# Adaptive-norm transformer block with softmax attention and ternary-weight feed-forward network

A Trainium2 kernel in raw Bass for eight cores, and a series of changes to it. Each change is traced through the code, then its result is given.

Each core processes one sample: it forms modulation vectors, writes the normalised, transposed input into `hA`, and runs 32 attention groups (8 head pairs by 4 query blocks) of 16 steps each. Across these steps the tensor engine emits scores and delayed value matmuls, while `run_jobs` slips in projection matmuls for later groups and `bg_tick` streams feed-forward weights through the four `stg` buffers to be averaged and rounded to ternary. Near the end `norm2_stages` reloads the attention result into `x2n`, which lies over `hA`, and quantises it for the gate and up matmuls in `emit_A`; `quant_stages` quantises their product for the down matmuls in `emit_C`. Each `Lane` is an engine with a completion counter, each `Flow` a DMA counter that rises by 16, and `need` places a wait on the consuming queue. Every token names work issued earlier in the program, so ordering depends on which token a buffer's next writer or reader holds.

## The inputs

The reference program's inputs, by name, type and shape, before any split over the cores:

~~~text
L0_attn_z: float32 [8, 2048, 1024]
L0_attn_W_qkv: float32 [3072, 1024]
L0_ffn_w_gate: float32 [4096, 1024]
L0_ffn_w_up: float32 [4096, 1024]
L0_ffn_w_down: float32 [1024, 4096]
L0_c: float32 [8, 1024]
L0_wmod: float32 [1024, 6144]
~~~

## The kernel

This version passes the check below.

~~~python
import numpy as np
import concourse.bass as bass
import concourse.mybir as mybir
from collections import deque
from concourse.bass_utils import run_bass_kernel_spmd
F32 = mybir.dt.float32
BF16 = mybir.dt.bfloat16
I32 = mybir.dt.int32
FP8 = mybir.dt.float8e4
AF = mybir.ActivationFunctionType
ALU = mybir.AluOpType
AX = mybir.AxisListType.X
D, T, NH, DH, NI = 1024, 2048, 16, 64, 4096
NP = NH // 2
NDB = D // 128
RND = 1.5 * 2.0 ** 23
EPS = 1e-5
ROOT = float(127 << 22)
TOP = 320.0
NPT = 8
class Lane:
    def __init__(self, nc, eng, name):
        self.e = eng
        self.sem = nc.alloc_semaphore("done_" + name)
        self.n = 0
        self.seen = {}
    def did(self, ins):
        ins.then_inc(self.sem, 1)
        self.n += 1
        return (self.sem, self.n)
    def need(self, *toks):
        for tok in toks:
            if tok is None:
                continue
            sem, val = tok
            if self.seen.get(id(sem), 0) < val:
                self.e.wait_ge(sem, val)
                self.seen[id(sem)] = val
class Flow:
    def __init__(self, nc, name):
        self.sem = nc.alloc_semaphore("dma_" + name)
        self.n = 0
    def go(self, lane, out, in_, **kw):
        lane.e.dma_start(out=out, in_=in_, **kw).then_inc(self.sem, 16)
        self.n += 16
        return (self.sem, self.n)
    def tok(self):
        return (self.sem, self.n) if self.n else None
def build_nc():
    nc = bass.Bass("TRN2", target_bir_lowering=False)
    PE, V = Lane(nc, nc.tensor, "pe"), Lane(nc, nc.vector, "dve")
    S, G = Lane(nc, nc.scalar, "act"), Lane(nc, nc.gpsimd, "pool")
    Y = Lane(nc, nc.sync, "sp")
    def din(name, shape, dt=F32):
        return nc.dram_tensor(name, shape, dt, kind="ExternalInput").ap()
    x_d = din("x", [T, D])
    xT_d = din("xT", [D, T])
    c_d = din("c", [1, D])
    wmod_d = din("wmodT", [6 * D, D])
    wqk_d = din("wqk", [NP * 128, 2048])
    wv_d = din("wv", [4 * 128, 2048])
    wg_d = din("wg", [128, 32768])
    wu_d = din("wu", [128, 32768])
    wd_d = din("wd", [128, 32768])
    identf_d = din("identf", [128, 128])
    onesf_d = din("onesf", [128, 128])
    onesb_d = din("onesb", [128, 128], BF16)
    bswap_d = din("bswap", [128, 128], BF16)
    cst_d = din("cst", [128, 4])
    x2_d = nc.dram_tensor("x2d", [4 * NP * 128, 512], F32, kind="Internal").ap()
    td_d = nc.dram_tensor("td", [128, 32768], FP8, kind="Internal").ap()
    out_d = nc.dram_tensor("outT", [D, T], F32, kind="ExternalOutput").ap()
    base = -(-nc.sbuf_base // 32) * 32
    KB = 1024
    def at(name, kb, shape, dt):
        return nc.alloc_sbuf_tensor_at(name, shape, dt, offset=base + int(kb * KB))[:]
    ident = at("ident", 0, [128, 128], F32)
    onesf = at("ones_f", 0.5, [128, 128], F32)
    onesb = at("ones_b", 1, [128, 128], BF16)
    bswap = at("b_swap", 1.25, [128, 128], BF16)
    cst = at("cst_s", 1.5, [128, 4], F32)
    modv = at("modv", 1.53125, [128, 48], F32)
    avec = at("avec", 1.71875, [128, 8], F32)
    bvec = at("bvec", 1.75, [128, 8], F32)
    gav = at("gav", 1.78125, [128, 8], F32)
    gbv = at("gbv", 1.8125, [128, 8], F32)
    gtmp = at("gtmp", 1.84375, [128, 16], F32)
    bns = at("bns", 1.90625, [128, 4 * 12], F32)
    bnm = at("bnm", 2.09375, [128, 8], F32)
    rstd = at("rstd", 2.125, [128, 8], F32)
    macc = at("macc", 206, [128, 96], F32)
    mstat = at("mstat", 2.34375, [128, 12], F32)
    nkm = at("nkm", 2.40625, [128, 16], F32)
    m1 = at("m1", 2.5625, [128, 16], F32)
    sc1 = at("sc1", 2.625, [128, 8], F32)
    sc2 = at("sc2", 2.65625, [128, 8], F32)
    o = 3
    tg = at("tg", o, [128, 32768], FP8)
    tu = at("tu", o + 32, [128, 32768], FP8)
    xin = [at("xin%d" % i, o + 4 * i, [128, 1024], F32) for i in range(8)]
    wm = [at("wm%d" % i, o + 32 + 4 * i, [128, 1024], F32) for i in range(6)]
    cB = at("cB", o + 56, [128, 1024], F32)
    mjunk = at("mjunk", o + 60, [128, 1024], F32)
    o = 67
    hA = at("hA", o, [128, NDB * T], BF16)
    o = 99
    Vt = [at("Vt%d" % i, o + 8 * i, [128, 32 * 128], BF16) for i in range(3)]
    Kz = [[at("Kz%d%d" % (i, h), o + 24 + 8 * i + 4 * h, [128, T], BF16) for h in range(2)]
          for i in range(2)]
    Qz = [[at("Qz%d%d" % (i, h), o + 40 + 2 * i + h, [128, 512], BF16) for h in range(2)]
          for i in range(3)]
    o = 145
    PT = [at("PT%d" % i, o + 2 * i, [128, 1024], BF16) for i in range(NPT)]
    o = 161
    wqk = [at("wqk%d" % i, o + 4 * i, [128, 2048], BF16) for i in range(2)]
    wv = at("wv", o + 8, [128, 2048], BF16)
    o = 173
    stg = [at("stg%d" % i, o + 4 * i, [128, 1024], F32) for i in range(4)]
    o = 189
    Rt = at("Rt", o, [128, 512], F32)
    Dt = at("Dt", o + 2, [128, 1024], F32)
    xr = [at("xr%d" % i, o + 6 + 2 * i, [128, 512], F32) for i in range(2)]
    sqn = [at("sqn%d" % i, o + 10 + i, [128, 512], BF16) for i in range(2)]
    yrt = at("yrt", o + 12, [128, 512], F32)
    tdo = [at("tdo%d" % i, o + 14 + i, [128, 1024], FP8) for i in range(2)]
    Dc = at("Dc", o + 16, [128, 32], F32)
    o = 67
    x2n = at("x2n", o, [128, 2048], F32)
    lb = [at("lb%d" % i, o + 8 + i, [128, 512], BF16) for i in range(2)]
    lq = [at("lq%d" % i, o + 10 + i, [128, 512], BF16) for i in range(2)]
    hq = [at("hq%d" % i, o + 12 + 4 * i, [128, 2048], BF16) for i in range(2)]
    lmu = at("lmu", o + 20, [128, 256], F32)
    lvr = at("lvr", o + 21, [128, 256], F32)
    lrs = at("lrs", o + 22, [128, 256], F32)
    alB = [at("alB%d" % i, o + 23 + i, [128, 256], F32) for i in range(2)]
    dg1 = at("dg1", o + 25, [128, 512], F32)
    lam = at("lam", o + 27, [128, 256], F32)
    s2B = at("s2B", o + 28, [128, 256], F32)
    gmB = [at("gmB%d" % i, o + 29 + i, [128, 256], F32) for i in range(2)]
    gup = [at("gup%d" % i, 99 + 32 * i, [128, 32 * 256], F32) for i in range(2)]
    gq = [at("gq%d" % i, 99 + 32 * i, [128, 16 * 1024], BF16) for i in range(2)]
    o = 163
    sg = [at("sg%d" % i, o + 2 * i, [128, 512], F32) for i in range(2)]
    o = 189
    vq = [at("vq%d" % i, o + 2 * i, [128, 512], F32) for i in range(2)]
    mab = at("mab", o + 4, [128, 4 * 256], F32)
    dg2 = at("dg2", o + 8, [128, 512], F32)
    mab1 = at("mab1", o + 10, [128, 256], F32)
    o = 167
    dt8 = [at("dt8%d" % i, o + 4 * i, [128, 4096], FP8) for i in range(3)]
    xo = [at("xo%d" % i, o + 12 + 2 * i, [128, 512], F32) for i in range(3)]
    ot = [at("ot%d" % i, o + 18 + 2 * i, [128, 512], F32) for i in range(2)]
    psS = nc.alloc_psum_tensor("psS", [128, 2048], F32)[:]
    psV = nc.alloc_psum_tensor("psV", [128, 1024], F32)[:]
    psA, psD = psV[:, 0:512], psV[:, 512:1024]
    psP = nc.alloc_psum_tensor("psP", [128, 1024], F32)[:]
    def bankS(i):
        return psS[:, i * 512:(i + 1) * 512]
    def bankP(i):
        return psP[:, i * 512:(i + 1) * 512]
    blk = nc.Block()
    blk.__enter__()
    f_c = Flow(nc, "const")
    for dst, src in [(cst, cst_d), (ident, identf_d), (onesf, onesf_d), (onesb, onesb_d),
                     (bswap, bswap_d)]:
        f_c.go(Y, dst, src)
    t_const = f_c.go(Y, cB, bass.AP(c_d.tensor, 0, [[0, 128], [1, D]]))
    for lane in (V, S, PE, G):
        lane.need(t_const)
    t_silc = S.did(S.e.activation(cB, cB, AF.Silu))
    f_wm = [Flow(nc, "wm%d" % i) for i in range(6)]
    wm_free = [None] * 6
    wm_tok = {}
    modt = {}
    def mod_load(k):
        b = k % 6
        Y.need(wm_free[b])
        wm_tok[k] = f_wm[b].go(Y, wm[b], wmod_d[k * 128:(k + 1) * 128, :])
    mj = {"t": None}
    def mod_dot(k):
        b = k % 6
        V.need(wm_tok[k], t_silc, mj["t"])
        t = V.did(V.e.scalar_tensor_tensor(mjunk, wm[b], 1.0, cB, ALU.mult, ALU.mult,
                                           accum_out=modv[:, k:k + 1]))
        mj["t"] = wm_free[b] = modt[k] = t
    def gate_vec(dst, col):
        src = modv[:, col:col + 8]
        tq, uq = gtmp[:, 0:8], gtmp[:, 8:16]
        V.need(modt[col + 7], gate_vec_t[0])
        a = V.did(V.e.tensor_scalar(tq, src, 0.25, None, ALU.max))
        b = V.did(V.e.tensor_scalar(uq, src, -0.25, None, ALU.min))
        c_ = V.did(V.e.tensor_scalar(dst, src, 0.0, None, ALU.is_ge))
        V.need(b)
        d_ = V.did(V.e.tensor_sub(tq, tq, uq))
        V.need(d_)
        e_ = V.did(V.e.tensor_mul(dst, dst, tq))
        V.need(e_)
        gate_vec_t[0] = V.did(V.e.tensor_add(dst, dst, uq))
        return gate_vec_t[0]
    gate_vec_t = [None]
    p_free = [None, None]
    p_next = [0]
    p_one = [False]
    def take_bank(b=None):
        if b is None:
            b = 1 if p_one[0] else p_next[0] % 2
            p_next[0] += 1
        PE.need(p_free[b])
        return b
    jobs = deque()
    job_state = {"cur": None, "due": 0.0}
    def job(n, needs, mm, after, cost):
        jobs.append((n, needs, mm, after))
        job_state["due"] += cost
    def run_jobs(budget):
        used = 0.0
        while used < budget:
            if job_state["cur"] is None:
                if not jobs:
                    return used
                n, needs, mm, after = jobs.popleft()
                needs()
                job_state["cur"] = [n, 0, mm, after, take_bank()]
            cur = job_state["cur"]
            ins, cost = cur[2](cur[1], bankP(cur[4]))
            cur[1] += 1
            used += cost
            job_state["due"] -= cost
            if cur[1] == cur[0]:
                tok = PE.did(ins)
                p_free[cur[4]] = cur[3](bankP(cur[4]), tok)
                job_state["cur"] = None
        return used
    f_wqk = [Flow(nc, "wqk%d" % i) for i in range(2)]
    f_wv = Flow(nc, "wv")
    wqk_tok, wv_tok = {}, {}
    wqk_free, wv_free = [None, None], [None]
    def load_wqk(c):
        G.need(wqk_free[c % 2])
        wqk_tok[c] = f_wqk[c % 2].go(G, wqk[c % 2], wqk_d[c * 128:(c + 1) * 128, :])
    def load_wv(p):
        G.need(wv_free[0])
        wv_tok[p] = f_wv.go(G, wv, wv_d[p * 128:(p + 1) * 128, :])
    exp_tok, s_tok, av_tok = {}, {}, {}
    k_tok, q_tok, v_tok = {}, {}, {}
    sq_free = [None, None]
    sq_n = [0]
    km_tok = {}
    def half(hd):
        return slice(64 * hd, 64 * hd + 64)
    def job_qk(c, w, n):
        wt = wqk[c % 2]
        if w:
            dst = [Kz[c % 2][h][half(h), n * 512:(n + 1) * 512] for h in range(2)]
            reader = s_tok.get((c - 2) * 64 + 63)
        else:
            dst = [Qz[(4 * c + n) % 3][h][half(h), :] for h in range(2)]
            reader = s_tok.get((4 * c + n - 3) * 16 + 15)
        sb = sq_n[0] % 2
        sq_n[0] += 1
        st = {}
        def needs():
            PE.need(wqk_tok[c])
        def mm(i, bank):
            return PE.e.matmul(bank, wt[:, (w * 8 + i) * 128:(w * 8 + i + 1) * 128],
                               hA[:, i * T + n * 512:i * T + (n + 1) * 512],
                               start=(i == 0), stop=(i == 7)), 1.0
        def after(bank, tok):
            wqk_free[c % 2] = tok
            V.need(tok, reader)
            V.did(V.e.tensor_copy(dst[0], bank[half(0), :]))
            t = V.did(V.e.tensor_copy(dst[1], bank[half(1), :]))
            if w:
                k_tok[(c, n)] = t
            else:
                st["q"] = t
            S.need(t, sq_free[sb])
            st["sq"] = S.did(S.e.activation(sqn[sb], bank, AF.Square))
            return st["sq"]
        job(8, needs, mm, after, 8.0)
        def needs_n():
            PE.need(st["sq"])
        def mm_n(i, bank):
            return PE.e.matmul(bank, bswap, sqn[sb], start=True, stop=True), 1.0
        def after_n(bank, tok):
            sq_free[sb] = tok
            V.need(tok)
            if w:
                t = V.did(V.e.reduce_max(nkm[:, n:n + 1], bank, axis=AX))
                if n == 3:
                    V.need(t)
                    a = V.did(V.e.reduce_max(nkm[:, 4:5], nkm[:, 0:4], axis=AX))
                    V.need(a)
                    a = V.did(V.e.tensor_scalar(nkm[:, 5:6].bitcast(I32),
                                                nkm[:, 4:5].bitcast(I32), 0.5, ROOT,
                                                ALU.mult, ALU.add))
                    V.need(a)
                    km_tok[c] = V.did(V.e.tensor_scalar(nkm[:, 6 + c % 2:7 + c % 2], nkm[:, 5:6],
                                                        -1.0, None, ALU.mult))
                return t
            t = V.did(V.e.tensor_scalar(yrt.bitcast(I32), bank.bitcast(I32), 0.5, ROOT,
                                        ALU.mult, ALU.add))
            V.need(t, km_tok[c])
            col = nkm[:, 6 + c % 2:7 + c % 2]
            qz = Qz[(4 * c + n) % 3]
            V.did(V.e.tensor_scalar(qz[0][64:65, :], yrt[64:65, :], col[64:65, :], TOP,
                                    ALU.mult, ALU.add))
            q_tok[(c, n)] = V.did(V.e.tensor_scalar(qz[1][0:1, :], yrt[0:1, :], col[0:1, :], TOP,
                                                    ALU.mult, ALU.add))
            return t
        return lambda: job(1, needs_n, mm_n, after_n, 1.0)
    def job_v(p, u):
        def needs():
            PE.need(wv_tok[p])
        def mm(i, bank):
            k, db = i // 8, i % 8
            kt = 2 * u + k
            return PE.e.matmul(bank[:, k * 256:(k + 1) * 256],
                               hA[:, db * T + kt * 128:db * T + (kt + 1) * 128],
                               wv[:, db * 256:(db + 1) * 256],
                               start=(db == 0), stop=(db == 7)), 0.5
        def after(bank, tok):
            wv_free[0] = tok
            for j in range(2):
                c = 2 * p + j
                V.need(tok, av_tok.get((c - 3) * 64 + 63), ones_tok)
                dst = Vt[c % 3][:, u * 512:(u + 1) * 512].rearrange(
                    "p (k h e) -> p k h e", k=2, h=2)[:, :, :, 0:64]
                src = bank.rearrange("p (k j h e) -> p k j h e", k=2, j=2, h=2)[:, :, j, :, :]
                t = V.did(V.e.tensor_copy(dst, src))
                v_tok[(c, u)] = t
            return t
        job(16, needs, mm, after, 8.0)
    for i in range(3):
        G.did(G.e.memset(Vt[i], 1.0))
    for i in range(3):
        for h in range(2):
            G.did(G.e.memset(Qz[i][h], 0.0))
    for i in range(2):
        for h in range(2):
            ones_tok = G.did(G.e.memset(Kz[i][h], 0.0))
            G.need(ones_tok)
            row = 64 * (1 - h)
            ones_tok = G.did(G.e.memset(Kz[i][h][row:row + 1, :], 1.0))
            G.need(ones_tok)
    V.need(ones_tok)
    PE.need(ones_tok)
    load_wqk(0)
    load_wv(0)
    load_wqk(1)
    f_x = [Flow(nc, "x%d" % i) for i in range(8)]
    x_tok, x_free = {}, [None] * 8
    def x_load(t):
        Y.need(x_free[t % 8])
        x_tok[t] = f_x[t % 8].go(Y, xin[t % 8], x_d[t * 128:(t + 1) * 128, :])
    for k in range(6):
        mod_load(k)
    for t in range(4):
        x_load(t)
    for k in range(6, 16):
        mod_dot(k - 6)
        mod_load(k)
    for k in range(10, 16):
        mod_dot(k)
    V.need(modt[15])
    t_avec = V.did(V.e.tensor_scalar(avec, modv[:, 8:16], 1.0, None, ALU.add))
    for t in range(4, 8):
        x_load(t)
    bankS_free = [None] * 4
    bns_t = [None]
    for n in range(4):
        xt = []
        for i in range(4):
            t = n * 4 + i
            xs = xin[t % 8]
            V.need(x_tok[t], bns_t[0])
            V.e.bn_stats(bns[:, i * 12:i * 12 + 6], xs[:, 0:512])
            a = V.did(V.e.bn_stats(bns[:, i * 12 + 6:i * 12 + 12], xs[:, 512:1024]))
            V.need(a)
            xt.append(V.did(V.e.bn_aggr(bnm[:, 2 * i:2 * i + 2], bns[:, i * 12:i * 12 + 12])))
        bns_t[0] = xt[3]
        S.need(xt[3])
        var4 = bass.AP(bnm.tensor, 1, [[8, 128], [2, 4]])
        sd = S.did(S.e.activation(rstd[:, 0:4], var4, AF.Sqrt, bias=cst[:, 0:1]))
        V.need(sd)
        rs = V.did(V.e.reciprocal(rstd[:, 4:8], rstd[:, 0:4]))
        V.need(rs)
        for i in range(4):
            t = n * 4 + i
            xt[i] = V.did(V.e.tensor_scalar(xin[t % 8], xin[t % 8], bnm[:, 2 * i:2 * i + 1],
                                            rstd[:, 4 + i:5 + i], ALU.subtract, ALU.mult))
        PE.need(xt[3])
        last = [None, None]
        for db in range(8):
            b = db % 4
            PE.need(bankS_free[b])
            for i in range(4):
                t = n * 4 + i
                ins = PE.e.transpose(bankS(b)[:, i * 128:(i + 1) * 128],
                                     xin[t % 8][:, db * 128:(db + 1) * 128], ident)
            tp = PE.did(ins)
            dst = hA[:, db * T + n * 512:db * T + (n + 1) * 512]
            if db % 2:
                S.need(tp, t_avec)
                bankS_free[b] = last[0] = S.did(S.e.activation(
                    dst, bankS(b), AF.Identity, scale=avec[:, db:db + 1], bias=modv[:, db:db + 1]))
            else:
                V.need(tp, t_avec)
                bankS_free[b] = last[1] = V.did(V.e.tensor_scalar(
                    dst, bankS(b), avec[:, db:db + 1], modv[:, db:db + 1], ALU.mult, ALU.add))
        for i in range(4):
            x_free[(n * 4 + i) % 8] = tp
        if n < 2:
            for i in range(4):
                x_load(8 + n * 4 + i)
        if n == 0:
            for k in range(16, 22):
                mod_load(k)
        PE.need(last[0], last[1])
        norm_k = job_qk(0, 1, n)
        job_v(0, 2 * n)
        norm_k()
        job_v(0, 2 * n + 1)
        run_jobs(1e9)
    job_qk(0, 0, 0)()
    run_jobs(1e9)
    f_st = [Flow(nc, "stg%d" % i) for i in range(4)]
    st_free = [None] * 4
    st_n = [0]
    tern_tok = {}
    mean_tok = [None, None, None]
    p1_last = [None]
    f_td = [Flow(nc, "tdo%d" % i) for i in range(2)]
    bg = deque()
    def piece_mean(m, k):
        src = (wg_d, wu_d, wd_d)[m]
        st = {}
        def load():
            b = st["b"] = st_n[0] % 4
            st_n[0] += 1
            Y.need(st_free[b])
            st["t"] = f_st[b].go(Y, stg[b], src[:, k * 1024:(k + 1) * 1024])
        def red():
            b = st["b"]
            V.need(st["t"])
            st_free[b] = mean_tok[m] = V.did(V.e.reduce_sum(
                macc[:, m * 32 + k:m * 32 + k + 1], stg[b], axis=AX, apply_absolute_value=True))
        return load, [red]
    def piece_tern(m, k):
        src = (wg_d, wu_d, wd_d)[m]
        st = {}
        def load():
            b = st["b"] = st_n[0] % 4
            st_n[0] += 1
            Y.need(st_free[b])
            st["t"] = f_st[b].go(Y, stg[b], src[:, k * 1024:(k + 1) * 1024])
        def p1():
            b = st["b"]
            G.need(st["t"], scale_tok[m])
            t = G.did(G.e.tensor_scalar(stg[b], stg[b], mstat[:, 4 * m + 1:4 * m + 2], RND,
                                        ALU.mult, ALU.add))
            G.need(t)
            st["p1"] = G.did(G.e.tensor_scalar(stg[b], stg[b], RND + 1.0, RND - 1.0,
                                               ALU.min, ALU.max))
        def p2():
            b = st["b"]
            if m < 2:
                dst = (tg, tu)[m][:, k * 1024:(k + 1) * 1024]
            else:
                dst = tdo[k % 2]
                V.need(f_td[k % 2].tok())
            V.need(st["p1"])
            if m == 0:
                V.need(x_free[7])
            t = V.did(V.e.tensor_scalar(dst, stg[b], -RND, None, ALU.add, saturate=False))
            st_free[b] = tern_tok[(m, k)] = t
            if m == 2:
                Y.need(t)
                f_td[k % 2].go(Y, td_d[:, k * 1024:(k + 1) * 1024], tdo[k % 2])
        return load, [p1, p2]
    scale_tok = [None, None, None]
    def job_scale(m):
        ms = mstat[:, 4 * m:4 * m + 4]
        def needs():
            V.need(mean_tok[m])
            t = V.did(V.e.reduce_sum(ms[:, 2:3], macc[:, m * 32:(m + 1) * 32], axis=AX))
            PE.need(t)
        def mm(i, bank):
            return PE.e.matmul(bank[:, 0:1], onesf, ms[:, 2:3], start=True, stop=True), 0.5
        def after(bank, tok):
            V.need(tok)
            t = V.did(V.e.tensor_scalar(ms[:, 0:1], bank[:, 0:1], 1.0 / (NI * D), 1e-5,
                                        ALU.mult, ALU.max))
            V.need(t)
            scale_tok[m] = V.did(V.e.reciprocal(ms[:, 1:2], ms[:, 0:1]))
            return t
        jobs.appendleft((1, needs, mm, after))
        job_state["due"] += 0.5
    def piece_mod(k):
        return (lambda: mod_load(k)), [lambda: mod_dot(k)]
    def vec_b():
        V.need(modt[39])
        vb_tok[0] = V.did(V.e.tensor_scalar(bvec, modv[:, 32:40], 1.0, None, ALU.add))
    vb_tok = [None]
    gv_tok = {}
    for m in range(2):
        for k in range(32):
            bg.append(piece_mean(m, k))
    bg.append((lambda: None, [lambda: job_scale(0)]))
    for k in range(24, 48):
        bg.append(piece_mod(k))
    bg.append((lambda: job_scale(1), [vec_b]))
    for m in range(2):
        for k in range(32):
            bg.append(piece_tern(m, k))
    for k in range(32):
        bg.append(piece_mean(2, k))
    bg.append((lambda: None, [lambda: job_scale(2)]))
    for k in range(32):
        bg.append(piece_tern(2, k))
    later = deque()
    def bg_tick(step, start=None):
        for _ in range(len(later)):
            when, part = later.popleft()
            if when <= step:
                part()
            else:
                later.append((when, part))
        if start and bg:
            load, parts = bg.popleft()
            load()
            for i, part in enumerate(parts):
                later.append((step + start + 3 * i, part))
    f_xr = [Flow(nc, "xr%d" % i) for i in range(2)]
    f_x2 = [Flow(nc, "x2s%d" % i) for i in range(2)]
    xr_tok = {}
    x2_tok = {}
    av_free = [None]
    den_free = [None]
    s_free = [None, None]
    def load_xr(g):
        c, q = g // 4, g % 4
        b = g % 2
        Y.need(f_x2[b].tok())
        xr_tok[g] = f_xr[b].go(Y, xr[b], xT_d[c * 128:(c + 1) * 128, q * 512:(q + 1) * 512])
    def emit_scores(s):
        g, kt = s // 16, s % 16
        c, q = g // 4, g % 4
        b = s % 2
        PE.need(s_free[b], k_tok[(c, kt // 4)], q_tok[(c, q)])
        for hd in range(2):
            ins = PE.e.matmul(bankS(2 * b + hd), Kz[c % 2][hd][:, kt * 128:(kt + 1) * 128],
                              Qz[g % 3][hd], start=True, stop=True)
        s_tok[s] = PE.did(ins)
    def emit_exp(s):
        b = s % 2
        S.need(s_tok[s], av_tok.get(s - NPT))
        exp_tok[s] = s_free[b] = S.did(S.e.activation(
            PT[s % NPT], psS[:, b * 1024:(b + 1) * 1024], AF.Exp, scale=0.125))
    def emit_av(s):
        g, kt = s // 16, s % 16
        c = g // 4
        if kt == 0:
            PE.need(av_free[0], den_free[0])
        PE.need(exp_tok[s], v_tok[(c, kt // 2)])
        for hd in range(2):
            vo = (kt * 2 + hd) * 128
            ins = PE.e.matmul((psA, psD)[hd], Vt[c % 3][:, vo:vo + 128],
                              PT[s % NPT][:, hd * 512:(hd + 1) * 512],
                              start=(kt == 0), stop=(kt == 15))
        av_tok[s] = PE.did(ins)
        if kt == 15:
            finish_group(g)
    def finish_group(g):
        c, q = g // 4, g % 4
        b = g % 2
        lo, hi = slice(0, 64), slice(64, 128)
        V.need(av_tok[g * 16 + 15])
        t = V.did(V.e.transpose(Dt[hi, :], psV[hi, :]))
        V.need(t)
        t = V.did(V.e.reciprocal(Dc[hi, :], Dt[hi, :].rearrange("p (j i) -> p j i", i=32)[:, :, 0]))
        V.need(t)
        t = V.did(V.e.transpose(Dt[hi, :].rearrange("p (j i) -> p j i", i=32),
                                Dc[hi, :].unsqueeze(2).broadcast_to([64, 32, 32])))
        V.need(t)
        V.did(V.e.tensor_tensor(Rt[lo, :], psA[lo, :], Dt[hi, 0:512], ALU.mult))
        t = V.did(V.e.tensor_tensor(Rt[hi, :], psD[lo, :], Dt[hi, 512:1024], ALU.mult))
        av_free[0] = den_free[0] = t
        V.need(t, xr_tok[g], gv_tok["a"])
        t = V.did(V.e.scalar_tensor_tensor(xr[b], Rt, gav[:, c:c + 1], xr[b], ALU.mult, ALU.add))
        Y.need(t)
        x2_tok[(c, q)] = f_x2[b].go(Y, x2_d[(q * NP + c) * 128:(q * NP + c + 1) * 128, :], xr[b])
        if g + 2 < 32:
            load_xr(g + 2)
    f_x2n = Flow(nc, "x2n")
    hq_tok, hq_free = {}, [None, None]
    al_tok = {}
    ln = {"x2n_free": None, "lb": [None, None], "lq": [None, None], "lam": None, "dg1": None}
    al_free = [None, None]
    def bc3(ap2, rep):
        return ap2.unsqueeze(1).broadcast_to([128, rep, ap2.shape[1]])
    def norm2_stages(g):
        q, off = g // 2, (g % 2) * 256
        st = {}
        x3 = x2n.rearrange("p (c t) -> p c t", c=8)
        def load():
            for c in range(NP):
                Y.need(x2_tok[(c, q)])
            Y.need(ln["x2n_free"], wqk_free[0], wqk_free[1])
            src = bass.AP(x2_d.tensor, q * NP * 128 * 512 + off,
                          [[512, 128], [128 * 512, NP], [1, 256]])
            st["x"] = f_x2n.go(Y, x3, src)
        def cast(j):
            def f():
                b = j % 2
                S.need(st["x"], ln["lb"][b], ln["lq"][b])
                S.e.activation(lb[b], x2n[:, j * 512:(j + 1) * 512], AF.Copy)
                st["c%d" % j] = S.did(S.e.activation(lq[b], x2n[:, j * 512:(j + 1) * 512],
                                                     AF.Square))
            return f
        def stat(j):
            def f():
                b = j % 2
                if j == 0:
                    st["b"] = take_bank(0)
                bank = bankP(st["b"])
                PE.need(st["c%d" % j])
                for k in range(2):
                    PE.e.matmul(bank[:, 0:256], onesb, lb[b][:, k * 256:(k + 1) * 256],
                                start=(j == 0 and k == 0), stop=False)
                for k in range(2):
                    ins = PE.e.matmul(bank[:, 256:512], onesb, lq[b][:, k * 256:(k + 1) * 256],
                                      start=False, stop=(j == 3 and k == 1))
                ln["lb"][b] = ln["lq"][b] = st["mm"] = PE.did(ins)
            return f
        def var():
            bank = bankP(st["b"])
            V.need(st["mm"])
            t = V.did(V.e.tensor_scalar(lmu, bank[:, 0:256], 1.0 / D, None, ALU.mult))
            V.need(t)
            t = V.did(V.e.tensor_mul(lrs, lmu, lmu))
            V.need(t)
            t = V.did(V.e.scalar_tensor_tensor(lvr, bank[:, 256:512], 1.0 / D, lrs,
                                               ALU.mult, ALU.subtract))
            p_free[st["b"]] = t
            S.need(t)
            st["sd"] = S.did(S.e.activation(lvr, lvr, AF.Sqrt, bias=cst[:, 0:1]))
        def apply1():
            V.need(st["sd"])
            t = V.did(V.e.reciprocal(lrs, lvr))
            V.need(t)
            a = V.did(V.e.tensor_mul(lmu, lmu, lrs))
            t = V.did(V.e.tensor_tensor(x3, x3, bc3(lrs, 8), ALU.mult))
            V.need(a, t)
            st["n"] = V.did(V.e.tensor_tensor(x3, x3, bc3(lmu, 8), ALU.subtract))
        def affine():
            S.need(st["n"], vb_tok[0])
            for c in range(8):
                sl = x2n[:, c * 256:(c + 1) * 256]
                t = S.did(S.e.activation(sl, sl, AF.Identity, scale=bvec[:, c:c + 1],
                                         bias=modv[:, 24 + c:25 + c]))
            st["h"] = t
        def absmax():
            V.need(st["h"], ln["lam"])
            st["am"] = V.did(V.e.tensor_reduce(lam, x2n.rearrange("p (c t) -> p t c", c=8),
                                               AX, ALU.max, apply_absolute_value=True))
        def maxT():
            b = st["b2"] = take_bank(0)
            PE.need(st["am"])
            for k in range(2):
                ins = PE.e.transpose(bankP(b)[:, k * 128:(k + 1) * 128],
                                     lam[:, k * 128:(k + 1) * 128], ident)
            ln["lam"] = tp = PE.did(ins)
            mm1 = m1[:, 2 * g:2 * g + 2]
            V.need(tp)
            t = V.did(V.e.reduce_max(mm1, bankP(b)[:, 0:256].rearrange("p (k t) -> p k t", k=2),
                                     axis=AX))
            p_free[b] = t
            V.need(t)
            t = V.did(V.e.tensor_scalar(mm1, mm1, EPS, None, ALU.max))
            V.need(t)
            t = V.did(V.e.reciprocal(sc1[:, 0:2], mm1))
            V.need(t)
            t = V.did(V.e.tensor_scalar(sc1[:, 0:2], sc1[:, 0:2], 127.0, None, ALU.mult))
            V.need(scale_tok[0])
            t = V.did(V.e.tensor_scalar(sc1[:, 2:4], mm1, mstat[:, 0:1], 1.0 / 127.0,
                                        ALU.mult, ALU.mult))
            V.need(t, ln["dg1"])
            for k in range(4):
                t = V.did(V.e.tensor_scalar(dg1[:, k * 128:(k + 1) * 128], ident,
                                            sc1[:, k:k + 1], None, ALU.mult))
            st["dg"] = t
        def spread():
            b = st["b3"] = take_bank(0)
            PE.need(st["dg"])
            for k in range(4):
                ins = PE.e.matmul(bankP(b)[:, k * 128:(k + 1) * 128], onesf,
                                  dg1[:, k * 128:(k + 1) * 128], start=True, stop=True)
            ln["dg1"] = t = PE.did(ins)
            V.need(t, al_free[g % 2])
            al_tok[g] = V.did(V.e.tensor_copy(alB[g % 2], bankP(b)[:, 256:512]))
            V.need(st["h"])
            t = V.did(V.e.tensor_tensor(x3, x3, bc3(bankP(b)[:, 0:256], 8), ALU.mult))
            p_free[b] = t
            V.need(t, hq_free[g % 2])
            hq_tok[g] = ln["x2n_free"] = V.did(V.e.tensor_scalar(
                hq[g % 2], x2n, RND, RND, ALU.add, ALU.subtract))
        return [load, lambda: None, cast(0), cast(1),
                lambda: (stat(0)(), cast(2)()), lambda: (stat(1)(), cast(3)()),
                stat(2), stat(3), var, apply1, affine, absmax, maxT, spread]
    gv = {"done": False}
    load_xr(0)
    load_xr(1)
    for k in range(16, 24):
        mod_dot(k)
        if k < 18:
            mod_load(k + 6)
    gv_tok["a"] = gate_vec(gav, 16)
    def queue_group(c, q):
        todo = [(c, 0, q + 1)] if q < 3 else []
        if c + 1 < NP:
            todo += [(c + 1, 1, n) for n in ((0,), (1,), (2, 3), ())[q]]
            todo += [(c + 1, 0, 0)] if q == 3 else []
        more = [((c + 1) // 2, 2 * q + u) for u in range(2)] if c % 2 and c + 1 < NP else []
        norm = None
        for t in todo:
            nxt = job_qk(*t)
            if norm:
                norm()
            norm = nxt
        for i, t in enumerate(more):
            job_v(*t)
            if norm and i == 0:
                norm()
                norm = None
        if norm:
            norm()
    LAST = 32 * 16
    av_due = deque(range(LAST))
    def due(s):
        return (s // 16) * 16 + 5.5 + 0.76 * (s % 16)
    side = deque()
    step = 0
    while av_due:
        s = step
        if s < LAST:
            g, kt = s // 16, s % 16
            c, q = g // 4, g % 4
            if kt == 0:
                run_jobs(1e9)
                queue_group(c, q)
                if q == 3 and c + 2 < NP:
                    load_wqk(c + 2)
                if q == 0 and c % 2 == 0 and c + 2 < NP:
                    load_wv((c + 2) // 2)
            emit_scores(s)
            emit_exp(s)
        while av_due and due(av_due[0]) <= s and av_due[0] <= s - 2:
            emit_av(av_due.popleft())
        if s < LAST:
            run_jobs(job_state["due"] / max(1, 15 - kt))
        if s >= 31 * 16:
            if not side and (0 not in hq_tok) and not gv["done"]:
                gv["done"] = True
                p_one[0] = True
                side.extend(norm2_stages(0))
            if side:
                side.popleft()()
        bg_tick(s, 7 if (s % 16) in (0, 3, 5, 8, 11, 13) else None)
        step += 1
    while side:
        side.popleft()()
    for _ in range(30):
        bg_tick(step)
        step += 1
    run_jobs(1e9)
    gv_tok["b"] = gate_vec(gbv, 40)
    f_dt = [Flow(nc, "dt%d" % i) for i in range(3)]
    f_xo = [Flow(nc, "xo%d" % i) for i in range(3)]
    f_out = [Flow(nc, "out%d" % i) for i in range(3)]
    dt_tok, xo_tok = {}, {}
    dt_free = [None] * 3
    g_free, u_free = [None, None], [None, None]
    sg_free = [None, None]
    gup_tok = {}
    mab_tok = {}
    gq_tok = {}
    gq_free = [None, None]
    gm_tok, gm_free = {}, [None, None]
    ff = {"s2": None, "s2free": None, "vq": [None, None], "mab_free": None, "dg2": None,
          "mab1": None}
    att_end = [av_tok[LAST - 1], exp_tok[LAST - 1], st_free]
    def run_side(n):
        for _ in range(n):
            if side:
                side.popleft()()
    def emit_A(g, hook):
        gb = gup[g % 2]
        PE.need(hq_tok[g])
        if g == 0:
            PE.need(exp_tok[LAST - 1], exp_tok[LAST - 2])
        def second(i):
            b = i % 2
            V.need(st_a[i][1], st_a[i][0])
            if i == 0 and g == 0:
                V.need(av_tok[LAST - 1])
            if i == 0:
                V.need(gq_free[g % 2])
            t = V.did(V.e.tensor_tensor(gb[:, i * 512:(i + 1) * 512], sg[b], bankS(2 + b),
                                        ALU.mult))
            sg_free[b] = u_free[b] = t
            gup_tok[(g, i)] = t
            if i % 4 == 3:
                V.need(t, ff["mab_free"], f_x2[0].tok(), f_x2[1].tok())
                v = gb[:, (i - 3) * 512:(i + 1) * 512].rearrange("p (o t) -> p t o", o=8)
                mab_tok[g] = V.did(V.e.tensor_reduce(
                    mab[:, (i // 4) * 256:(i // 4 + 1) * 256], v, AX, ALU.max,
                    apply_absolute_value=True))
        st_a = {}
        for i in range(16):
            b = i % 2
            if g == 0:
                PE.need(tern_tok[(0, 2 * i + 1)], tern_tok[(1, 2 * i + 1)])
            PE.need(g_free[b])
            for o_ in range(2):
                for db in range(8):
                    w = ((2 * i + o_) * 8 + db) * 128
                    ins = PE.e.matmul(bankS(b)[:, o_ * 256:(o_ + 1) * 256], tg[:, w:w + 128],
                                      hq[g % 2][:, db * 256:(db + 1) * 256],
                                      start=(db == 0), stop=(db == 7))
            tG = PE.did(ins)
            PE.need(u_free[b])
            for o_ in range(2):
                for db in range(8):
                    w = ((2 * i + o_) * 8 + db) * 128
                    ins = PE.e.matmul(bankS(2 + b)[:, o_ * 256:(o_ + 1) * 256], tu[:, w:w + 128],
                                      hq[g % 2][:, db * 256:(db + 1) * 256],
                                      start=(db == 0), stop=(db == 7))
            tU = PE.did(ins)
            hq_free[g % 2] = tU
            V.need(tG, al_tok[g], sg_free[b])
            ty = V.did(V.e.tensor_tensor(
                sg[b].rearrange("p (o t) -> p o t", o=2),
                bankS(b).rearrange("p (o t) -> p o t", o=2), bc3(alB[g % 2], 2), ALU.mult))
            g_free[b] = al_free[g % 2] = ty
            S.need(ty)
            st_a[i] = (S.did(S.e.activation(sg[b], sg[b], AF.Silu)), tU)
            if i:
                second(i - 1)
            hook(i)
        second(15)
    def quant_stages(g):
        gb, gqb = gup[g % 2], gq[g % 2]
        st = {}
        def comb():
            V.need(mab_tok[g], ff["mab1"])
            st["m"] = ff["mab_free"] = V.did(V.e.reduce_max(
                mab1, mab.rearrange("p (j t) -> p t j", j=4), axis=AX))
        def maxT():
            b = take_bank(1)
            PE.need(st["m"])
            for k in range(2):
                ins = PE.e.transpose(bankP(b)[:, k * 128:(k + 1) * 128],
                                     mab1[:, k * 128:(k + 1) * 128], ident)
            ff["mab1"] = tp = PE.did(ins)
            V.need(tp)
            m2, s2, gm = sc2[:, 0:2], sc2[:, 2:4], sc2[:, 4:6]
            t = V.did(V.e.reduce_max(m2, bankP(b)[:, 0:256].rearrange("p (k t) -> p k t", k=2),
                                     axis=AX))
            p_free[b] = t
            V.need(t)
            t = V.did(V.e.tensor_scalar(m2, m2, EPS, None, ALU.max))
            V.need(t)
            t = V.did(V.e.reciprocal(s2, m2))
            V.need(t)
            t = V.did(V.e.tensor_scalar(s2, s2, 127.0, None, ALU.mult))
            a = V.did(V.e.tensor_mul(gm, m2, m1[:, 2 * g:2 * g + 2]))
            V.need(a, scale_tok[1], scale_tok[2])
            a = V.did(V.e.tensor_scalar(gm, gm, mstat[:, 4:5], mstat[:, 8:9], ALU.mult, ALU.mult))
            V.need(a)
            a = V.did(V.e.tensor_scalar(gm, gm, 1.0 / (127.0 * 127.0), None, ALU.mult))
            V.need(a, ff["dg2"])
            for k in range(4):
                t = V.did(V.e.tensor_scalar(dg2[:, k * 128:(k + 1) * 128], ident,
                                            sc2[:, 2 + k:3 + k], None, ALU.mult))
            st["dg"] = t
        def spread():
            b = take_bank(1)
            PE.need(st["dg"])
            for k in range(4):
                ins = PE.e.matmul(bankP(b)[:, k * 128:(k + 1) * 128], onesf,
                                  dg2[:, k * 128:(k + 1) * 128], start=True, stop=True)
            ff["dg2"] = t = PE.did(ins)
            V.need(t, gm_free[g % 2])
            st["s2"] = V.did(V.e.tensor_copy(s2B, bankP(b)[:, 0:256]))
            p_free[b] = gm_tok[g] = V.did(V.e.tensor_copy(gmB[g % 2], bankP(b)[:, 256:512]))
        def quant(i):
            def f():
                b = i % 2
                V.need(st["s2"], ff["vq"][b], f_x2[0].tok(), f_x2[1].tok())
                t = V.did(V.e.tensor_tensor(
                    vq[b].rearrange("p (o t) -> p o t", o=2),
                    gb[:, i * 512:(i + 1) * 512].rearrange("p (o t) -> p o t", o=2),
                    bc3(s2B, 2), ALU.mult))
                S.need(t)
                t = S.did(S.e.activation(vq[b], vq[b], AF.Identity, bias=cst[:, 1:2]))
                G.need(t)
                ff["vq"][b] = gq_tok[(g, i)] = G.did(G.e.tensor_scalar(
                    gqb[:, i * 1024:i * 1024 + 512], vq[b], RND, None, ALU.subtract))
            return f
        return [comb, maxT, spread] + [quant(i) for i in range(16)]
    c_n = [0]
    cp = {"fin": [None, None], "ot": [None, None]}
    def c_loads(g, dp):
        n = c_n[0]
        c_n[0] += 1
        q, off = g // 2, (g % 2) * 256
        for k in range(2):
            d = 2 * dp + k
            b = (2 * n + k) % 3
            Y.need(dt_free[b])
            if n == 0:
                Y.need(f_td[0].tok(), f_td[1].tok(), *st_free)
            dt_tok[(g, d)] = (f_dt[b].go(Y, dt8[b], td_d[:, d * 4096:(d + 1) * 4096]), b)
        b = n % 3
        Y.need(f_out[b].tok())
        src = bass.AP(x2_d.tensor, (q * NP + 2 * dp) * 128 * 512 + off,
                      [[512, 128], [128 * 512, 2], [1, 256]])
        xo_tok[(g, dp)] = (f_xo[b].go(Y, xo[b].rearrange("p (k t) -> p k t", k=2), src), b)
    def emit_C(g, hook, nxt):
        gqb = gq[g % 2]
        for dp in range(4):
            b = dp % 2
            bank = (psA, psD)[b]
            PE.need((av_free, den_free)[b][0])
            for k in range(2):
                d = 2 * dp + k
                tok, wb = dt_tok[(g, d)]
                PE.need(tok)
                for oc in range(32):
                    if k == 0 and oc % 2 == 0:
                        PE.need(gq_tok[(g, oc // 2)])
                    ins = PE.e.matmul(bank[:, k * 256:(k + 1) * 256],
                                      dt8[wb][:, oc * 128:(oc + 1) * 128],
                                      gqb[:, (oc // 2) * 1024 + (oc % 2) * 256:
                                          (oc // 2) * 1024 + (oc % 2) * 256 + 256],
                                      start=(oc == 0), stop=(oc == 31))
                    if oc == 15:
                        hook(None)
                dt_free[wb] = tC = PE.did(ins)
                hook(None)
            nxt(dp)
            V.need(tC, gm_tok[g], gv_tok["b"], cp["ot"][b])
            for k in range(2):
                d = 2 * dp + k
                t = V.did(V.e.scalar_tensor_tensor(
                    ot[b][:, k * 256:(k + 1) * 256], bank[:, k * 256:(k + 1) * 256],
                    gbv[:, d:d + 1], gmB[g % 2], ALU.mult, ALU.mult))
            (av_free, den_free)[b][0] = gm_free[g % 2] = t
            tok, xb = xo_tok[(g, dp)]
            G.need(t, tok)
            t = G.did(G.e.tensor_tensor(xo[xb], xo[xb], ot[b], ALU.add))
            cp["ot"][b] = t
            Y.need(t)
            q0 = g * 256
            dst = bass.AP(out_d.tensor, 2 * dp * 128 * T + q0, [[T, 128], [128 * T, 2], [1, 256]])
            f_out[xb].go(Y, dst, xo[xb].rearrange("p (k t) -> p k t", k=2))
        gq_free[g % 2] = tC
    def hook_A(i):
        run_side(2)
        if bg or later:
            bg_tick(step + 6 * hook_n[0], 5 if bg else None)
            run_jobs(1e9)
            hook_n[0] += 1
    hook_n = [0]
    def drain_side():
        while side:
            side.popleft()()
    def mixed(a, b):
        a, b = deque(a), deque(b)
        while a or b:
            if a:
                side.append(a.popleft())
            if b:
                side.append(b.popleft())
    def next_loads(g):
        def nxt(dp):
            if dp < 3:
                c_loads(g, dp + 1)
            elif g < 7:
                c_loads(g + 1, 0)
        return nxt
    mixed(norm2_stages(1), [])
    emit_A(0, hook_A)
    drain_side()
    mixed(quant_stages(0), norm2_stages(2))
    emit_A(1, hook_A)
    while bg or later:
        hook_A(0)
    c_loads(0, 0)
    for g in range(1, 8):
        drain_side()
        mixed(quant_stages(g), norm2_stages(g + 2) if g + 2 < 8 else [])
        emit_C(g - 1, lambda _: run_side(1), next_loads(g - 1))
        if g < 7:
            emit_A(g + 1, hook_A)
    drain_side()
    emit_C(7, lambda _: None, next_loads(7))
    for b in range(3):
        Y.need(f_out[b].tok())
    blk.__exit__(None, None, None)
    return nc
_cache = {}
def kernel(L0_attn_z, L0_attn_W_qkv, L0_ffn_w_gate, L0_ffn_w_up, L0_ffn_w_down,
           L0_c, L0_wmod):
    import ml_dtypes
    f32 = np.float32
    z = np.asarray(L0_attn_z, f32)
    B = z.shape[0]
    ac = np.ascontiguousarray
    W = np.asarray(L0_attn_W_qkv, f32).reshape(NP, 2, 3, DH, NDB, 128)
    W = W.transpose(2, 0, 5, 4, 1, 3).reshape(3, NP, 128, NDB, 128)
    wqk = ac(np.stack([W[0], W[1]], axis=2).reshape(NP * 128, 2048))
    wv = ac(W[2].reshape(4, 2, 128, NDB, 128).transpose(0, 2, 3, 1, 4).reshape(4 * 128, 2048))
    def ffn_in(w):
        return ac(np.asarray(w, f32).reshape(32, 128, NDB, 128).transpose(3, 0, 2, 1)
                  .reshape(128, 32768))
    wd = ac(np.asarray(L0_ffn_w_down, f32).reshape(NDB, 128, 32, 128).transpose(3, 0, 2, 1)
            .reshape(128, 32768))
    bd = np.zeros((128, 128), ml_dtypes.bfloat16)
    bd[:64, 64:] = 1
    bd[64:, :64] = 1
    shared = {
        "wmodT": ac(np.asarray(L0_wmod, f32).T), "wqk": wqk, "wv": wv,
        "wg": ffn_in(L0_ffn_w_gate), "wu": ffn_in(L0_ffn_w_up), "wd": wd,
        "identf": np.eye(128, dtype=f32), "onesf": np.ones((128, 128), f32),
        "onesb": np.ones((128, 128), ml_dtypes.bfloat16), "bswap": bd,
        "cst": np.tile(np.array([[EPS, RND, -RND, 0.0]], f32), (128, 1)),
    }
    if "nc" not in _cache:
        _cache["nc"] = build_nc()
    nc = _cache["nc"]
    in_maps = []
    for b in range(B):
        m = dict(shared)
        m["x"] = ac(z[b])
        m["xT"] = ac(z[b].T)
        m["c"] = ac(np.asarray(L0_c[b], f32).reshape(1, D))
        in_maps.append(m)
    res = run_bass_kernel_spmd(nc, in_maps, core_ids=list(range(B)))
    out = np.stack([ac(np.asarray(r["outT"]).T) for r in res.results])
    return out.astype(np.float32)
~~~

## The check

Each version is built for the chip and then run in the instruction-level simulator with its race detector on. The run must end, and the outputs must be finite and agree with the reference within bounds. A version can fail by a data race (a PSUM bank conflict among them), a semaphore race, a deadlock, NaN or inf, wrong values, a read of memory that it has not written, or a refusal by the build. The simulator fills memory that was never written with NaN and refuses most reads of bytes that still belong to an earlier tile.

## Change 1, to the kernel above

~~~diff
--- before.py
+++ after.py
@@ -759,7 +759,7 @@
             emit_av(av_due.popleft())
         if s < LAST:
             run_jobs(job_state["due"] / max(1, 15 - kt))
-        if s >= 31 * 16:
+        if s >= 28 * 16 + 16 + 20 and s % 3 == 0:
             if not side and (0 not in hq_tok) and not gv["done"]:
                 gv["done"] = True
                 p_one[0] = True
~~~

The change starts norm2_stages(0) in group 30 instead of at the start of group 31, and, inside the loop, runs one of its stages only on steps divisible by three. Two things are to be checked: whether the wqk_free tokens that load() waits on cover every matmul that reads the hA bytes under x2n, and whether no queued job still holds bank 0 of psP when stat(0) takes it.

`x2n` starts at 67 KB, the base of `hA`, and its 8192 bytes per partition cover blocks i = 0 and i = 1. The last projection, `job_qk(7, 0, 3)`, is queued at step 480 with `due` at 9; budgets 9/15, 8/14 and so on emit matmul i at step 480 + i. `load()` runs at step 486, before `after`, so `wqk_free[1]` still names `job_qk(7, 0, 2)`.

The newest PE point on the sync queue is `av_tok[479]`, through `finish_group(29)` at step 481; the `st_free` reductions it awaits were issued by step 482 and add none. Matmuls complete in program order (the Trainium skill, "TensorE: Matmul & The Clock Gate"), so i = 0 is covered. Matmul i = 1 follows that token, and its read of `hA` is unordered against the DMA into `x2n`.

The projection ends at step 487 and its norm job, on bank 1 under `p_one[0]`, at 488. `stat(0)` comes at step 498, after `PE.need(p_free[b])`, with no job open. Bank 0 is safe; the load is not.

Verdict: it fails with a data race.

Result: the version failed with a data race.

~~~text
RaceCondition: Single-core race (core 0)
WRITE(x2n_120) without proper synchronization with prior op READ(hA_81) which is PE instruction #3135, but this WRITE is only synchronized with PE instructions through #3134. The current op is SDMA packets on HWDGE queue of SP (qSPDynamicHW) engines 0,1,2,3,4,5,6,7,8,9,10,11,12,13,14,15 (#289 on engine 0).
Prior Instruction I-7404 :  PE Matmult out=[dt.float32@psP_set:[[1024, 128], [1, 512]]] in=[dt.bfloat16@hA_81_set+3584:[[16384, 128], [1, 512]], dt.bfloat16@wqk1_104_set+128:[[2048, 128], [1, 128]]] start_tensor_calc=False stop_tensor_calc=False tile_size=(128, 128) tile_position=(0, 0) 
[cut]
~~~

## Change 2, to the kernel above

~~~diff
--- before.py
+++ after.py
@@ -274,9 +274,11 @@
                 k_tok[(c, n)] = t
             else:
                 st["q"] = t
-            S.need(t, sq_free[sb])
-            st["sq"] = S.did(S.e.activation(sqn[sb], bank, AF.Square))
-            return st["sq"]
+            G.need(t, sq_free[sb])
+            G.need(G.did(G.e.tensor_tensor(sqn[sb][half(0), :], dst[0], dst[0], ALU.mult)))
+            st["sq"] = G.did(G.e.tensor_tensor(sqn[sb][half(1), :], dst[1], dst[1], ALU.mult))
+            G.need(st["sq"])
+            return t
         job(8, needs, mm, after, 8.0)
         def needs_n():
             PE.need(st["sq"])
~~~

The change computes the squares in sqn on gpsimd from the copies in dst, instead of on the scalar engine from PSUM, and frees the bank at the vector copy. Two things are to be checked: whether both halves of sqn[sb] are written before mm_n reads them, and whether the gpsimd reads of Kz and Qz finish before the vector engine writes those bytes again.

`dst[0]` is on partitions 0–63 and `dst[1]` on 64–127. Both copies increment the vector counter, so waiting for `t` means both have landed. Gpsimd fills `sqn[sb][half(0), :]`, waits, then fills `sqn[sb][half(1), :]` and stores that token in `st["sq"]`. `PE.need(st["sq"])` therefore finds all 128 partitions written before `bswap` multiplies them. A slot returns two `job_qk` calls later, and its older norm job is queued ahead, so `sq_free[sb]` names the matmul that last read it. The bank's only readers are the two copies, so returning `t` frees it correctly.

A `Kz` block is rewritten two pairs later and a `Qz` slot three groups later. Each rewrite waits on `reader`, the last score matmul on the old contents, at `(c - 2) * 64 + 63` or `(4 * c + n - 3) * 16 + 15`. On the PE those scores stand behind the norm matmul, which waited for `st["sq"]`, so the gpsimd reads have ended. The writes to `qz[0][64:65, :]` and `qz[1][0:1, :]` lie outside the halves gpsimd reads.

Verdict: it passes the check.

Result: the version passed the check.

## Change 3, to the kernel above

~~~diff
--- before.py
+++ after.py
@@ -606,7 +606,7 @@
         def load():
             for c in range(NP):
                 Y.need(x2_tok[(c, q)])
-            Y.need(ln["x2n_free"], wqk_free[0], wqk_free[1])
+            Y.need(ln["x2n_free"])
             src = bass.AP(x2_d.tensor, q * NP * 128 * 512 + off,
                           [[512, 128], [128 * 512, NP], [1, 256]])
             st["x"] = f_x2n.go(Y, x3, src)
~~~

The change removes the two wqk_free tokens from the waits before the load of x2n in norm2_stages. Two things are to be checked: whether the sync queue's other waits place the first x2n load after the last matmul that reads the hA bytes beneath it, and whether ln["x2n_free"] orders each later load after the last access to x2n by the group before.

The last reader of `hA` is `job_qk(7, 0, 3)`, queued at step 480 with 9 due, which emits its eight matmuls one a step through step 487. There `after` issues `V.need(tok, reader)` and two counted copies, and `bg_tick` then issues the reduction of `piece_mean(2, 26)`, loaded into `stg[2]` at step 480. At step 491 `piece_mean(2, 30)` takes `stg[2]`, so the sync queue waits for a vector count that includes those copies. Matmuls complete in program order (the Trainium skill, "TensorE: Matmul & The Clock Gate"), so all projection reads have ended. The first `x2n` load follows on that queue at step 496.

`ln["x2n_free"]` is the token of the `tensor_scalar` that reads `x2n` into `hq[g % 2]`, the last operation of `spread`. The scalar casts precede it through `st["mm"]`, which `var` awaits; `affine` precedes it through `V.need(st["h"])`; the vector accesses lie within its count. `side` is emptied before the next group's stages are queued, so every later load holds the preceding group's token.

Verdict: it passes the check.

Result: the version passed the check.

## Change 4, on top of change 2

~~~diff
--- before.py
+++ after.py
@@ -751,7 +751,7 @@
             if kt == 0:
                 run_jobs(1e9)
                 queue_group(c, q)
-                if q == 3 and c + 2 < NP:
+                if q == 0 and c + 2 < NP:
                     load_wqk(c + 2)
                 if q == 0 and c % 2 == 0 and c + 2 < NP:
                     load_wv((c + 2) // 2)
~~~

The change issues load_wqk(c + 2) at the first query group of pair c instead of the fourth. Two things are to be checked: whether the wqk_free[c % 2] token held at that moment covers every job_qk matmul for pair c that reads wqk[c % 2], and whether the gpsimd queue can meet that wait without holding back the sqn squares that pending jobs need.

Before the loop the program runs `job_qk(0, 1, n)` for four n and `job_qk(0, 0, 0)`. At step 0 `queue_group(0, 0)` queues `job_qk(0, 0, 1)` and `job_qk(1, 1, 0)` without emitting them, and `load_wqk(2)` is called next. `wqk_free[0]` is then the token of `job_qk(0, 0, 0)`, while n = 1, 2 and 3 of pair 0, 24 matmuls, have yet to read `wqk[0]`.

So `G.need(wqk_free[c % 2])` passes and the DMA writes pair 2's weights into the slot, taking its counter from 16 to 32. When `job_qk(0, 0, 1)` starts, `needs` asks for `wqk_tok[0]`, a count of 16 that the first load already met. Its matmul i = 0 reads `wqk[0]` with nothing ordering it against that DMA, and can multiply by another pair's weights.

The gpsimd wait itself can be met. Here it names a matmul issued before the loop, and any gpsimd work that the PE needs before that matmul is already ahead of the wait on the gpsimd queue. The squares of pending jobs follow the load without a circle, so the weight slot alone breaks.

Verdict: it fails with a data race.

Result: the version failed with a data race.

~~~text
RaceCondition: Single-core race (core 0)
READ(wqk0_103) without proper synchronization with prior op WRITE(wqk0_103) that updates dma_wqk0 to 32, but this READ only waited on dma_wqk0 >= 16. The prior op is SDMA packets on SWDGE queue 0 (qPoolDynamic) engines 0,1,2,3,4,5,6,7,8,9,10,11,12,13,14,15 (#3 on engine 0).
Prior Instruction I-956 :  PL DMACopy out=[dt.bfloat16@wqk0_103_set:[[2048, 128], [1, 2048]]] in=[dt.float32@wqk_set+524288:[[2048, 128], [1, 2048]]] queue=qPoolDynamic mode=Copy oob_is_err=True cce_op=AluOpType.bypass single_packet=False ant_dge_precooked=False  update:S[dma_wqk0]+=16
[cut]
~~~

## Change 5, on top of change 2

~~~diff
--- before.py
+++ after.py
@@ -608,7 +608,7 @@
         def load():
             for c in range(NP):
                 Y.need(x2_tok[(c, q)])
-            Y.need(ln["x2n_free"], wqk_free[0], wqk_free[1])
+            Y.need(ln["x2n_free"])
             src = bass.AP(x2_d.tensor, q * NP * 128 * 512 + off,
                           [[512, 128], [128 * 512, NP], [1, 256]])
             st["x"] = f_x2n.go(Y, x3, src)
~~~

With the squares on gpsimd, the change drops wqk_free[0] and wqk_free[1] from the waits before the x2n load. Two things are to be checked: whether every projection matmul reading the hA bytes under x2n is ordered before that load by waits that remain on the sync queue, and whether the later writes of lb, lq and hq over hA also follow those matmuls.

In the version it starts from, gpsimd squares read `dst`, only projection matmuls read `hA` in the attention loop, and `after` still issues `V.need(tok, reader)` before its copies. The last projection, `job_qk(7, 0, 3)`, emits one matmul at each of steps 480 to 487. In step 487 the vector queue takes that wait, the two copies, and then the reduction of `piece_mean(2, 26)` in `stg[2]`. `piece_mean(2, 30)` reuses `stg[2]` at step 491, so `Y.need(st_free[b])` holds the sync queue until that reduction's count. Matmuls complete in program order, hence all eight have ended before the `x2n` load issued at step 496.

`lb` and `lq` occupy 75–79 KB, block i = 2 of `hA`; the two `hq` buffers occupy 79–87 KB, blocks 3 and 4. The scalar queue no longer waits on projection copies, but `cast` waits on `st["x"]`, the completion of that load, before writing `lb` or `lq`. `hq` is written by the vector queue in `spread`, behind its own earlier wait on `tok`. Both sets of writes follow the matmuls.

Verdict: it passes the check.

Result: the version passed the check.
